# A change to a kernel

A Trainium2 kernel in Tile for eight cores. Each change is traced through the code before it is run; then its result is given, and at the end why.

## The inputs

From the reference program:

~~~python
kernel_name = 'mk_adj_preln_d1_adj_r2_890202'
_drawn_inputs = setup_float32
def setup_float32(seed: int=0):
    np.random.seed(seed)
    _w = jnp.asarray
    def _rec_inputs():
        import jax
        import jax.numpy as jnp
        _gk = jax.random.key(0)
        x = -0.0005207 + 1.001 * jax.random.normal(jax.random.fold_in(_gk, 1), (8192, 128), jnp.float32)
        _a = jax.random.bernoulli(jax.random.fold_in(_gk, 2), 0.000976562, (8192, 8192))
        _a = jnp.logical_or(_a, jnp.swapaxes(_a, -1, -2))
        _a = jnp.logical_or(_a, jnp.eye(8192, dtype=bool))
        _af = _a.astype(jnp.float32)
        _af = _af * jax.random.uniform(jax.random.fold_in(_gk, 3), (8192, 8192), jnp.float32, 0.05, 1)
        adj = _af
        return (x, adj)
    x, adj = _rec_inputs()
    def _L0_gnn_setup():
        import jax, jax.numpy as jnp
        import numpy as np
        N = 8192
        IN_DIM = 128
        OUT_DIM = 128
        def _message(X, A, W):
            deg = jnp.sum(A, axis=1, keepdims=True)
            A_norm = A / jnp.where(deg > 0, deg, 1.0)
            return A_norm @ X @ W
        key = jax.random.key(0)
        k1, k2, k3, k4 = jax.random.split(key, 4)
        X = jax.random.normal(k1, (N, IN_DIM), dtype=jnp.float32)
        A = jax.random.uniform(k2, (N, N), dtype=jnp.float32)
        W_in = jax.random.normal(k3, (IN_DIM, OUT_DIM), dtype=jnp.float32) / np.sqrt(IN_DIM)
        W_out = jax.random.normal(k4, (IN_DIM, OUT_DIM), dtype=jnp.float32) / np.sqrt(IN_DIM)
        return {'X': X, 'A': A, 'W_in': W_in, 'W_out': W_out}
    _L0_gnn_all = _L0_gnn_setup()
    _L0_gnn_in = {k: v for k, v in _L0_gnn_all.items() if k in ('W_in', 'W_out')}
    del _L0_gnn_all
    return {'x': x, 'adj': adj, 'L0_gnn_W_in': _L0_gnn_in['W_in'], 'L0_gnn_W_out': _L0_gnn_in['W_out']}
def setup_float32(seed=0):
    import zlib
    import numpy as np
    out = dict(_drawn_inputs(seed))
    spreads = {}
    factors = {}
    for name, (base, spread) in spreads.items():
        noise = np.random.default_rng([zlib.crc32(name.encode()), seed]).standard_normal(out[name].shape)
        drawn = base * np.exp(spread * noise) if base else spread * noise
        out[name] = jnp.asarray(drawn.astype(out[name].dtype))
    for name, factor in factors.items():
        out[name] = (out[name] * factor).astype(out[name].dtype)
    return out
def setup_inputs():
    return {k: jnp.asarray(v).astype(jnp.bfloat16) for k, v in setup_float32(0).items()}
~~~

## The kernel

This version passes the check below.

~~~python
import concourse.bass as bass
import concourse.tile as tile
from concourse import mybir
from concourse.masks import make_identity
from concourse.replica_groups import get_cc_xor_peer_info
from contextlib import ExitStack
FP32 = mybir.dt.float32
BF16 = mybir.dt.bfloat16
U32 = mybir.dt.uint32
ALU = mybir.AluOpType
ACTF = mybir.ActivationFunctionType
GROUPS = [list(range(8))]
EPS = 1e-5
W = 130
RING = 6
def input_shard_spec():
    return {}
def kernel(tc, ins, outs):
    nc = tc.nc
    x, adj = ins["x"], ins["adj"]
    w_in, w_out = ins["L0_gnn_W_in"], ins["L0_gnn_W_out"]
    out = outs[0]
    with ExitStack() as es:
        const = es.enter_context(tc.tile_pool(name="const", bufs=1))
        lpool = es.enter_context(tc.tile_pool(name="lpool", bufs=RING))
        tpool = es.enter_context(tc.tile_pool(name="tpool", bufs=2))
        spool = es.enter_context(tc.tile_pool(name="spool", bufs=3))
        zpool = es.enter_context(tc.tile_pool(name="zpool", bufs=2))
        ps = es.enter_context(
            tc.tile_pool(name="ps", bufs=1, space=bass.MemoryType.PSUM)
        )
        pid = nc.sync.partition_id()
        xs = const.tile([128, 4, 256], BF16, name="xs")
        xv = x[:, :].rearrange("(g k c q s) d -> c k g q (s d)", g=4, k=4, c=8, s=2)
        def load_x(eng, core, k):
            return eng.dma_start(
                out=xs[:, k, :],
                in_=xv[bass.ds(core, 1), k, :, :, :].rearrange("o g q e -> (o g) q e"),
            )
        wi = const.tile([128, 128], BF16, name="wi")
        wo = const.tile([128, 128], BF16, name="wo")
        epst = const.tile([128, 1], FP32, name="epst")
        nc.gpsimd.memset(epst[:], EPS)
        warm = const.tile([128, 1], FP32, name="warm")
        load_x(nc.sync, pid, 0)
        nc.scalar.activation(warm[:], epst[:], ACTF.Sqrt)
        av = adj[:, :].rearrange(
            "(a t c r s) (g k j) -> c t k g r s a j", a=4, t=4, c=8, s=2, g=4, k=4
        )
        lt = {}
        def load(kp, t2, behind=None):
            t = lpool.tile([128, 2, 4, 512], BF16, name="lt")
            lt[kp, t2] = t
            for g in range(4):
                last = nc.sync.dma_start(
                    out=t[32 * g : 32 * g + 32, :, :, :],
                    in_=av[bass.ds(pid, 1), t2, kp, g, :, :, :, :].rearrange(
                        "o r s a j -> (o r) s a j"
                    ),
                )
                if behind is not None:
                    follow(last, behind, "the first exchange goes ahead of the loads")
                    behind = None
        gran = [(kp, t2) for kp in range(4) for t2 in range(4)]
        load(*gran[0])
        load_x(nc.sync, pid, 1)
        load(*gran[1])
        idle = const.tile([128, 512], BF16, name="idle")
        nc.vector.memset(idle[:], 0.0)
        def keep_warm(n):
            pw = ps.tile([128, 512], FP32, name="z3")
            for _ in range(n):
                nc.tensor.matmul(
                    pw[:], lhsT=idle[:, 0:128], rhs=idle[:], start=True, stop=True
                )
        keep_warm(10)
        ident = const.tile([128, 128], BF16, name="ident")
        make_identity(nc, ident[:])
        sel = const.tile([128, 2, 4, 32], BF16, name="sel")
        for a in range(2):
            rows = slice(64 * a, 64 * a + 64)
            nc.gpsimd.tensor_copy(
                sel[rows, :, :, :],
                ident[rows, rows]
                .rearrange("p (j r) -> p j r", j=2)[:, :, None, :]
                .to_broadcast([64, 2, 4, 32]),
            )
        nc.gpsimd.dma_start(out=wi[:], in_=w_in[:, :])
        gall = const.tile([128, 4, 8, 2 * W], BF16, name="gall")
        zrecv = [const.tile([128, 8, 256], BF16, name=f"zrecv{k}") for k in range(4)]
        oall = const.tile([128, 4, 8, 256], BF16, name="oall")
        cs012 = const.tile([128, 8, 3, 2], FP32, name="cs012")
        cs3 = const.tile([128, 8, 2, 2], FP32, name="cs3")
        crecv012 = const.tile([128, 8, 3, 2], FP32, name="crecv012")
        crecv3 = const.tile([128, 8, 2, 2], FP32, name="crecv3")
        cc = es.enter_context(
            tc.collective(
                replica_groups=GROUPS,
                shared_outs=[gall[:], *[z[:] for z in zrecv], oall[:], crecv012[:], crecv3[:]],
                sems=14,
            )
        )
        st = const.tile([128, 8, 6], FP32, name="st")
        mv = const.tile([128, 8, 2], FP32, name="mv")
        rstd = const.tile([128, 8], FP32, name="rstd")
        hh = spool.tile([128, 2, 8, 128], BF16, name="scr")
        hn, hT = hh[:, 0, :, :], hh[:, 1, :, :]
        h4 = const.tile([128, 4, 8, 128], BF16, name="h4")
        gmine = const.tile([128, 4, 2, W], BF16, name="gmine")
        nc.gpsimd.memset(gmine[:, :, :, 128:130], 1.0)
        def stats(kp):
            for t in (2 * kp, 2 * kp + 1):
                d0 = 128 * (t % 2)
                nc.vector.bn_stats(st[:, t, :], xs[:, kp, d0 : d0 + 128])
            for t in (2 * kp, 2 * kp + 1):
                nc.vector.bn_aggr(mv[:, t, :], st[:, t, :])
        def root(t0, t1):
            return nc.scalar.activation(
                rstd[:, t0:t1], mv[:, t0:t1, 1], ACTF.Sqrt, bias=epst[:]
            )
        def recip(t0, t1):
            return nc.vector.reciprocal(rstd[:, t0:t1], rstd[:, t0:t1])
        def scale(kp, eng):
            for t in (2 * kp, 2 * kp + 1):
                d0 = 128 * (t % 2)
                last = eng.tensor_scalar(
                    hn[:, t, :],
                    xs[:, kp, d0 : d0 + 128],
                    mv[:, t, 0:1],
                    rstd[:, t : t + 1],
                    op0=ALU.subtract,
                    op1=ALU.mult,
                )
            return last
        pts, phs, pgs = {}, {}, {}
        def turn(kps, bank):
            pts[kps] = ps.tile([128, 2 * len(kps), 128], BF16, name=bank)
            for n, kp in enumerate(kps):
                for s in range(2):
                    nc.tensor.transpose(
                        pts[kps][:, 2 * n + s, :], hn[:, 2 * kp + s, :], ident[:]
                    )
        def spread(kp, banks):
            for half in range(2):
                phs[kp, half] = ps.tile([128, 2, 256], FP32, name=banks[half])
            for j in range(2):
                for half in range(2):
                    rows = slice(64 * half, 64 * half + 64)
                    nc.tensor.matmul(
                        phs[kp, half][:, j, :],
                        lhsT=sel[rows, j, :, :].rearrange("p g r -> p (g r)"),
                        rhs=hn[rows, 2 * kp : 2 * kp + 2, :].rearrange(
                            "p t d -> p (t d)"
                        ),
                        start=True,
                        stop=True,
                        tile_position=(64 * half, 0),
                    )
        def keep_columns(kps):
            nc.scalar.activation(
                hT[:, 2 * kps[0] : 2 * kps[-1] + 2, :], pts[kps][:], ACTF.Relu
            )
        def keep_rows(kp, a2, on_dve=False):
            dst = h4[:, 2 * a2 : 2 * a2 + 2, 2 * kp : 2 * kp + 2, :].rearrange(
                "p a t d -> p a (t d)"
            )
            if on_dve:
                nc.vector.tensor_scalar(dst, phs[kp, a2][:], 0.0, None, op0=ALU.max)
            else:
                nc.scalar.activation(dst, phs[kp, a2][:], ACTF.Relu)
        def project(kps, bank):
            pgs[kps] = ps.tile([128, len(kps), 2, 128], FP32, name=bank)
            for n, kp in enumerate(kps):
                for s in range(2):
                    nc.tensor.matmul(
                        pgs[kps][:, n, s, :],
                        lhsT=hT[:, 2 * kp + s, :],
                        rhs=wi[:],
                        start=True,
                        stop=True,
                    )
        def keep_projected(kps):
            nc.scalar.copy(
                gmine[:, kps[0] : kps[-1] + 1, :, 0:128], pgs[kps][:]
            )
        def follow(later, earlier, reason):
            tc.add_manual_dep(
                later.ins,
                earlier.ins.name,
                mybir.DependencyInfo(
                    mybir.DependencyClass.Sync, mybir.DependencyReason.DATA
                ),
                reason=reason,
            )
        def send_g(kp, behind=None):
            inc = cc.remote_dma_broadcast_einops(
                gall[:, kp, :, :],
                gmine[:, kp, :, :].rearrange("p s w -> p (s w)"),
                remote_sem=cc.sems[kp],
                repeat="R p f -> S p R f",
            )
            if behind is not None:
                follow(cc.last_trigger, behind, "the first loads go ahead of the exchange")
            cc.wait_inc(cc.sems[kp], inc, acquire=[gall[:, kp, :, :]])
        zb = {}
        tt = {}
        zs = {}
        yb = [None] * 3
        junk_a = const.tile([128, 1024], BF16, name="junk_a")
        junk_v = [const.tile([128, 512], BF16, name=f"junk_v{i}") for i in range(2)]
        xo = const.tile([128, 8, 128], FP32, name="xo")
        slot_of = {0: (2, 0), 1: (2, 1), 2: (0, 0), 3: (0, 1), 4: (1, 0), 5: (1, 1), 6: (0, 2), 7: (1, 2)}
        def y_of(i):
            bank, slot = slot_of[i]
            return yb[bank][:, slot, :]
        def do_z(kp, t2, ss=(0, 1)):
            if t2 == 0 and ss[0] == 0:
                zb[kp] = [ps.tile([128, 512], FP32, name=f"z{g}") for g in range(4)]
                zs[kp] = zpool.tile([128, 8, 256], BF16, name="zs")
            for s in ss:
                for a in range(4):
                    for g in range(4):
                        nc.tensor.matmul(
                            zb[kp][g][:],
                            lhsT=h4[32 * g : 32 * g + 32, a, 2 * t2 + s, :],
                            rhs=lt[kp, t2][32 * g : 32 * g + 32, s, a, :],
                            start=(t2 == 0 and s == 0 and a == 0),
                            stop=(t2 == 3 and s == 1 and a == 3),
                            tile_position=(32 * g, 0),
                        )
        def evac_z(kp):
            for g in range(4):
                dst = zs[kp][:, :, 64 * g : 64 * g + 64]
                src = zb[kp][g][:].rearrange("p (c j) -> p c j", c=8)
                if kp == 3 and g % 2 == 0:
                    nc.vector.tensor_copy(dst, src)
                else:
                    nc.scalar.copy(dst, src)
        def do_t(kp, t2):
            if t2 == 0:
                tt[kp] = tpool.tile([128, 8, 1024, 2], BF16, name="tt")
            src = (
                lt[kp, t2][:]
                .rearrange("p s a j -> p (s a j)")
                .bitcast(U32)
                .rearrange("p (a b c) -> p b a c", a=8, b=8)
            )
            dst = (
                tt[kp][:]
                .rearrange("p b i s -> p (b i s)")
                .bitcast(U32)
                .rearrange("p (b t a r) -> p t b a r", b=8, t=4, a=8)
            )
            for b in range(0, 8, 4):
                done = nc.vector.transpose(dst[:, t2, b : b + 4, :, :], src[:, b : b + 4, :, :])
            return done
        halved = {}
        def sum_at(kp, b, s, h):
            return cs012[:, b, kp, s : s + 1] if kp < 3 else cs3[:, b, s, h : h + 1]
        def rows_of(kp, h):
            return (0, 1024) if kp < 3 else (512 * h, 512 * h + 512)
        def halve(kp, bs, h=0):
            i0, i1 = rows_of(kp, h)
            half = (i1 - i0) // 2
            for b in bs:
                f = spool.tile([128, 512, 2], FP32, name="scr")
                nc.gpsimd.tensor_tensor(
                    f[:, 0:half, :],
                    tt[kp][:, b, i0 : i0 + half, :],
                    tt[kp][:, b, i0 + half : i1, :],
                    op=ALU.add,
                )
                halved[kp, b, h] = f[:, 0:half, :]
        def sum_on_act(kp, bs, h=0):
            i0, i1 = rows_of(kp, h)
            for b in bs:
                src = halved.get((kp, b, h), tt[kp][:, b, i0:i1, :])
                n = src.shape[1]
                for s in range(2):
                    junk = junk_a[:, n * (s % (1024 // n)) :][:, 0:n]
                    if (kp, b, h) in halved:
                        junk = src[:, :, s]
                    nc.scalar.activation(
                        junk,
                        src[:, :, s],
                        ACTF.Copy,
                        accum_out=sum_at(kp, b, s, h),
                    )
        def sum_on_dve(kp, bs, h=0):
            i0, i1 = rows_of(kp, h)
            half = (i1 - i0) // 2
            for b in bs:
                for s in range(2):
                    nc.vector.scalar_tensor_tensor(
                        junk_v[s][:, 0:half],
                        tt[kp][:, b, i0 : i0 + half, s],
                        1.0,
                        tt[kp][:, b, i0 + half : i1, s],
                        op0=ALU.mult,
                        op1=ALU.add,
                        accum_out=sum_at(kp, b, s, h),
                    )
        def send_z(kp):
            inc = cc.remote_dma_broadcast_einops(
                zrecv[kp][:],
                zs[kp][:],
                remote_sem=cc.sems[4 + kp],
                rearrange="R p S f -> S p R f",
            )
            cc.wait_inc(cc.sems[4 + kp], inc, acquire=[zrecv[kp][:]])
        def send_c(last):
            dst, src = (crecv3, cs3) if last else (crecv012, cs012)
            dst = dst[:].rearrange("p c k s -> p c (k s)")
            sem = cc.sems[13 if last else 12]
            inc = cc.remote_dma_broadcast_einops(
                dst,
                src[:].rearrange("p c k s -> p c (k s)"),
                remote_sem=sem,
                rearrange="R p S f -> S p R f",
            )
            cc.wait_inc(sem, inc, acquire=[dst])
        def do_y(kp, t2, tiles=(0, 1)):
            if yb[0] is None:
                for i in range(3):
                    yb[i] = ps.tile([128, 3, 129], FP32, name=f"y{i}")
            for b0 in (0, 4):
                for i in [2 * t2 + n for n in tiles]:
                    for b in range(b0, b0 + 4):
                        for s in range(2):
                            nc.tensor.matmul(
                                y_of(i),
                                lhsT=tt[kp][:, b, 128 * i : 128 * i + 128, s],
                                rhs=gall[:, kp, b, s * W : s * W + 129],
                                start=(kp == 0 and b == 0 and s == 0 and slot_of[i][1] == 0),
                                stop=(kp == 3 and b == 7 and s == 1),
                                skip_group_check=True,
                            )
        def guarded_reciprocal(dst, src, low):
            nc.vector.tensor_scalar(low, src, 0.0, None, op0=ALU.is_le)
            nc.vector.scalar_tensor_tensor(
                dst, src, 0.0, low, op0=ALU.max, op1=ALU.add
            )
            nc.vector.reciprocal(dst, dst)
        rc = const.tile([128, 8], FP32, name="rc")
        rr = const.tile([128, 8], FP32, name="rr")
        low = const.tile([128, 8], FP32, name="low")
        cdeg = const.tile([128, 8], FP32, name="cdeg")
        def do_rc(last):
            if last:
                some, src, axis = (
                    slice(6, 8),
                    crecv3[:].rearrange("p c s h -> p s c h"),
                    mybir.AxisListType.XY,
                )
                dst = cdeg[:, some]
            else:
                some, src, axis = (
                    slice(0, 6),
                    crecv012[:].rearrange("p c k s -> p k s c"),
                    mybir.AxisListType.X,
                )
                dst = cdeg[:, some].rearrange("p (k s) -> p k s", k=3)
            nc.vector.tensor_reduce(dst, src, axis=axis, op=ALU.add)
            guarded_reciprocal(rc[:, some], cdeg[:, some], low[:, some])
        zsum = const.tile([128, 3, 256], BF16, name="zsum")
        zpart = const.tile([128, 4, 256], BF16, name="zpart")
        def reduce_z(kp):
            zr = zrecv[kp]
            f4 = spool.tile([128, 4, 256], FP32, name="scr")
            nc.gpsimd.tensor_tensor(
                f4[:], zr[:, 0:4, :], zr[:, 4:8, :], op=ALU.add
            )
            nc.gpsimd.tensor_tensor(
                f4[:, 0:2, :], f4[:, 0:2, :], f4[:, 2:4, :], op=ALU.add
            )
            nc.gpsimd.tensor_tensor(
                zsum[:, kp, :], f4[:, 0, :], f4[:, 1, :], op=ALU.add
            )
        def reduce_last():
            zr = zrecv[3]
            nc.gpsimd.tensor_tensor(
                zpart[:], zr[:, 0:4, :], zr[:, 4:8, :], op=ALU.add
            )
        def do_xo(kp):
            if kp % 2 == 0:
                pzs[kp // 2] = ps.tile([128, 4, 128], FP32, name="m")
            pz = pzs[kp // 2]
            parts = [zpart[:, c, :] for c in range(4)]
            if kp < 3:
                parts = [zsum[:, kp, :]]
            for s in range(2):
                for c, part in enumerate(parts):
                    nc.tensor.matmul(
                        pz[:, 2 * (kp % 2) + s, :],
                        lhsT=part.rearrange("p (m s) -> p s m", s=2)[:, s, :],
                        rhs=wo[:],
                        start=(c == 0),
                        stop=(c == len(parts) - 1),
                    )
        pzs = {}
        def keep_xo(kp):
            for s in range(2):
                nc.vector.scalar_tensor_tensor(
                    xo[:, 2 * kp + s, :],
                    pzs[kp // 2][:, 2 * (kp % 2) + s, :],
                    rc[:, 2 * kp + s : 2 * kp + s + 1],
                    xs[:, kp, 128 * s : 128 * s + 128],
                    op0=ALU.mult,
                    op1=ALU.add,
                )
        ov = out[:, :].rearrange("(g k c q s) d -> k g q c (s d)", g=4, k=4, c=8, s=2)
        def finish_tiles(kp, tiles=(0, 1)):
            if len(tiles) == 2:
                two = slice(2 * kp, 2 * kp + 2)
                bank, slot = slot_of[2 * kp]
                guarded_reciprocal(
                    rr[:, two], yb[bank][:, slot : slot + 2, 128], low[:, two]
                )
            for s in tiles:
                i = 2 * kp + s
                if len(tiles) == 1:
                    guarded_reciprocal(
                        rr[:, i : i + 1], y_of(i)[:, 128:129], low[:, i : i + 1]
                    )
                nc.vector.scalar_tensor_tensor(
                    oall[:, kp, 0, 128 * s : 128 * s + 128],
                    y_of(i)[:, 0:128],
                    rr[:, i : i + 1],
                    xo[:, i, :],
                    op0=ALU.mult,
                    op1=ALU.add,
                )
        def finish(kp):
            for arm in tc.SwitchCoreId([mybir.EngineType.Pool], n=512):
                rank = arm.logical % 8
                if rank == 0:
                    arrivals = 0
                    for r in range(1, 8):
                        to = get_cc_xor_peer_info(
                            arm.logical + r, r, node_id_4=arm.node_id_4
                        )
                        arrivals += bin(to.peer_dma_mask).count("1")
                    cc.wait_inc(
                        cc.sems[8 + kp], arrivals, acquire=[oall[:, kp, 1:8, :]]
                    )
                else:
                    to = get_cc_xor_peer_info(
                        arm.logical, rank, node_id_4=arm.node_id_4
                    )
                    cc.remote_dma(
                        oall[:, kp, rank, :],
                        oall[:, kp, 0, :],
                        remote_sem=cc.sems[8 + kp],
                        pid=to.peer_pid,
                        routing_id=to.peer_routing_id,
                        dma_engine_mask=to.peer_dma_mask,
                    )
        def write_out():
            with tc.If(pid == 0):
                for kp in range(4):
                    for g in range(4):
                        nc.sync.dma_start(
                            out=ov[kp, g, :, :, :],
                            in_=oall[32 * g : 32 * g + 32, kp, :, :],
                        )
        es.enter_context(
            tc.manual_schedule(
                engines={
                    mybir.EngineType.PE,
                    mybir.EngineType.DVE,
                    mybir.EngineType.Activation,
                    mybir.EngineType.Pool,
                }
            )
        )
        def step_sums(kp, projected=None):
            halve(kp, (5,))
            evac_z(kp)
            if projected:
                keep_projected(projected)
            send_z(kp)
            halve(kp, (6, 7))
            if kp == 2:
                reduce_z(1)
            sum_on_dve(kp, (0, 1, 2))
            sum_on_act(kp, (3, 5, 4, 6, 7))
            if kp == 2:
                send_c(False)
            if kp != 1:
                reduce_z(kp)
        stats(0)
        root(0, 2)
        recip(0, 2)
        scale(0, nc.vector)
        spread(0, ("y0", "m"))
        keep_rows(0, 0)
        keep_rows(0, 1, True)
        turn((0,), "y1")
        keep_columns((0,))
        keep_warm(3)
        project((0,), "y2")
        keep_projected((0,))
        stats(1)
        root(2, 4)
        send_g(0, recip(2, 4))
        first = scale(1, nc.vector)
        load_x(nc.sync, pid, 2)
        load_x(nc.sync, pid, 3)
        for n in range(2, 16):
            load(*gran[n], behind=first if n == 2 else None)
        nc.gpsimd.dma_start(out=wo[:], in_=w_out[:, :])
        do_t(0, 0)
        do_z(0, 0)
        spread(1, ("y0", "m"))
        turn((1,), "y1")
        keep_rows(1, 0)
        keep_rows(1, 1)
        keep_columns((1,))
        stats(2)
        stats(3)
        root(4, 8)
        recip(4, 8)
        scale(2, nc.vector)
        scale(3, nc.vector)
        do_t(0, 1)
        do_z(0, 1)
        project((1,), "y1")
        keep_projected((1,))
        do_y(0, 0, (0,))
        spread(2, ("y0", "m"))
        keep_rows(2, 0)
        keep_rows(2, 1)
        do_y(0, 0, (1,))
        turn((2, 3), "y1")
        keep_columns((2, 3))
        do_y(0, 1)
        spread(3, ("y1", "m"))
        keep_rows(3, 0)
        keep_rows(3, 1)
        send_g(1, do_t(0, 2))
        do_t(0, 3)
        do_z(0, 2)
        do_z(0, 3)
        project((2, 3), "m")
        do_y(0, 2, (0,))
        do_y(0, 2, (1,))
        do_y(0, 3)
        step_sums(0, (2, 3))
        send_g(2, do_t(1, 0))
        do_t(1, 1)
        do_z(1, 0)
        do_z(1, 1)
        do_t(1, 2)
        do_z(1, 2)
        do_y(1, 0)
        send_g(3, do_t(1, 3))
        do_z(1, 3)
        step_sums(1)
        do_y(1, 1)
        do_y(1, 2)
        do_y(1, 3)
        do_t(2, 0)
        do_t(2, 1)
        do_z(2, 0)
        do_z(2, 1)
        do_t(2, 2)
        do_z(2, 2)
        do_y(2, 0)
        do_t(2, 3)
        do_z(2, 3)
        step_sums(2)
        do_y(2, 1)
        do_y(2, 2)
        do_t(3, 0)
        do_t(3, 1)
        do_z(3, 0)
        do_z(3, 1)
        do_t(3, 2)
        do_z(3, 2)
        sum_on_dve(3, (0, 1))
        sum_on_act(3, (2, 3, 4, 5, 6, 7))
        do_t(3, 3)
        do_z(3, 3)
        evac_z(3)
        send_z(3)
        do_y(2, 3, (0,))
        do_xo(0)
        do_xo(1)
        do_rc(False)
        keep_xo(0)
        keep_xo(1)
        do_y(3, 0)
        finish_tiles(0)
        finish(0)
        sum_on_act(3, (4, 5, 6, 7), 1)
        sum_on_dve(3, (0, 1, 2, 3), 1)
        do_y(3, 1)
        do_xo(2)
        finish_tiles(1)
        finish(1)
        send_c(True)
        reduce_last()
        do_y(3, 2)
        keep_xo(2)
        finish_tiles(2)
        finish(2)
        do_y(3, 3, (0,))
        do_y(2, 3, (1,))
        do_xo(3)
        do_rc(True)
        keep_xo(3)
        finish_tiles(3, (0,))
        do_y(3, 3, (1,))
        finish_tiles(3, (1,))
        finish(3)
        write_out()
~~~

## The check

Each version is built for the chip and then run in the instruction-level simulator with its race detector on. The run must end, and the outputs must be finite and agree with the reference within bounds. A version can fail by a data race, a semaphore race, a deadlock, NaN or inf, wrong values, a read of memory that it has not written, or a refusal by the build. The simulator fills memory that was never written with NaN and refuses most reads of bytes that still belong to an earlier tile. Tile gives a tile its slot at its first write; tiles of one tag take their slots in the order in which the code first writes them, while other ready work may be reordered; a deadlock over slots is found when the kernel is built.

## Change 1, to the kernel above

~~~diff
--- before.py
+++ after.py
@@ -89,9 +89,9 @@
         gall = const.tile([128, 4, 8, 2 * W], BF16, name="gall")
         zrecv = [const.tile([128, 8, 256], BF16, name=f"zrecv{k}") for k in range(4)]
         oall = const.tile([128, 4, 8, 256], BF16, name="oall")
-        cs012 = const.tile([128, 8, 3, 2], FP32, name="cs012")
+        cs012 = const.tile([128, 8, 4, 2], FP32, name="cs012")
         cs3 = const.tile([128, 8, 2, 2], FP32, name="cs3")
-        crecv012 = const.tile([128, 8, 3, 2], FP32, name="crecv012")
+        crecv012 = const.tile([128, 8, 4, 2], FP32, name="crecv012")
         crecv3 = const.tile([128, 8, 2, 2], FP32, name="crecv3")
         cc = es.enter_context(
             tc.collective(
@@ -256,9 +256,9 @@
             return done
         halved = {}
         def sum_at(kp, b, s, h):
-            return cs012[:, b, kp, s : s + 1] if kp < 3 else cs3[:, b, s, h : h + 1]
+            return cs012[:, b, kp + h, s : s + 1] if kp < 3 else cs3[:, b, h, s : s + 1]
         def rows_of(kp, h):
-            return (0, 1024) if kp < 3 else (512 * h, 512 * h + 512)
+            return (0, 1024) if kp < 2 else (512 * h, 512 * h + 512)
         def halve(kp, bs, h=0):
             i0, i1 = rows_of(kp, h)
             half = (i1 - i0) // 2
@@ -346,21 +346,22 @@
         low = const.tile([128, 8], FP32, name="low")
         cdeg = const.tile([128, 8], FP32, name="cdeg")
         def do_rc(last):
-            if last:
-                some, src, axis = (
-                    slice(6, 8),
-                    crecv3[:].rearrange("p c s h -> p s c h"),
-                    mybir.AxisListType.XY,
-                )
-                dst = cdeg[:, some]
-            else:
-                some, src, axis = (
-                    slice(0, 6),
-                    crecv012[:].rearrange("p c k s -> p k s c"),
-                    mybir.AxisListType.X,
-                )
-                dst = cdeg[:, some].rearrange("p (k s) -> p k s", k=3)
-            nc.vector.tensor_reduce(dst, src, axis=axis, op=ALU.add)
+            halves, k = (crecv3[:], 3) if last else (crecv012[:, :, 2:4, :], 2)
+            nc.vector.tensor_reduce(
+                cdeg[:, 2 * k : 2 * k + 2],
+                halves.rearrange("p c h s -> p s c h"),
+                axis=mybir.AxisListType.XY,
+                op=ALU.add,
+            )
+            some = slice(6, 8)
+            if not last:
+                some = slice(0, 6)
+                nc.vector.tensor_reduce(
+                    cdeg[:, 0:4].rearrange("p (k s) -> p k s", k=2),
+                    crecv012[:, :, 0:2, :].rearrange("p c k s -> p k s c"),
+                    axis=mybir.AxisListType.X,
+                    op=ALU.add,
+                )
             guarded_reciprocal(rc[:, some], cdeg[:, some], low[:, some])
         zsum = const.tile([128, 3, 256], BF16, name="zsum")
         zpart = const.tile([128, 4, 256], BF16, name="zpart")
@@ -473,21 +474,6 @@
                 }
             )
         )
-        def step_sums(kp, projected=None):
-            halve(kp, (5,))
-            evac_z(kp)
-            if projected:
-                keep_projected(projected)
-            send_z(kp)
-            halve(kp, (6, 7))
-            if kp == 2:
-                reduce_z(1)
-            sum_on_dve(kp, (0, 1, 2))
-            sum_on_act(kp, (3, 5, 4, 6, 7))
-            if kp == 2:
-                send_c(False)
-            if kp != 1:
-                reduce_z(kp)
         stats(0)
         root(0, 2)
         recip(0, 2)
@@ -521,7 +507,7 @@
         root(4, 8)
         recip(4, 8)
         scale(2, nc.vector)
-        scale(3, nc.vector)
+        scale(3, nc.gpsimd)
         do_t(0, 1)
         do_z(0, 1)
         project((1,), "y1")
@@ -531,8 +517,6 @@
         keep_rows(2, 0)
         keep_rows(2, 1)
         do_y(0, 0, (1,))
-        turn((2, 3), "y1")
-        keep_columns((2, 3))
         do_y(0, 1)
         spread(3, ("y1", "m"))
         keep_rows(3, 0)
@@ -541,11 +525,20 @@
         do_t(0, 3)
         do_z(0, 2)
         do_z(0, 3)
+        turn((2, 3), "m")
+        halve(0, (5,))
+        evac_z(0)
+        keep_columns((2, 3))
+        send_z(0)
+        halve(0, (6, 7))
+        sum_on_dve(0, (0, 1, 2))
+        sum_on_act(0, (3,))
+        do_y(0, 2)
+        do_y(0, 3)
         project((2, 3), "m")
-        do_y(0, 2, (0,))
-        do_y(0, 2, (1,))
-        do_y(0, 3)
-        step_sums(0, (2, 3))
+        keep_projected((2, 3))
+        sum_on_act(0, (5, 4, 6, 7))
+        reduce_z(0)
         send_g(2, do_t(1, 0))
         do_t(1, 1)
         do_z(1, 0)
@@ -555,7 +548,13 @@
         do_y(1, 0)
         send_g(3, do_t(1, 3))
         do_z(1, 3)
-        step_sums(1)
+        halve(1, (5,))
+        evac_z(1)
+        send_z(1)
+        halve(1, (6, 7))
+        sum_on_dve(1, (0, 1, 2))
+        sum_on_act(1, (3, 5, 4, 6, 7))
+        reduce_z(1)
         do_y(1, 1)
         do_y(1, 2)
         do_y(1, 3)
@@ -563,43 +562,52 @@
         do_t(2, 1)
         do_z(2, 0)
         do_z(2, 1)
+        sum_on_dve(2, (0,))
+        sum_on_act(2, (1, 2, 3, 4, 5, 6, 7))
         do_t(2, 2)
         do_z(2, 2)
         do_y(2, 0)
         do_t(2, 3)
         do_z(2, 3)
-        step_sums(2)
+        evac_z(2)
+        send_z(2)
+        sum_on_dve(2, (0, 1, 2, 3), 1)
+        sum_on_act(2, (4, 5, 6, 7), 1)
+        send_c(False)
+        reduce_z(2)
         do_y(2, 1)
         do_y(2, 2)
         do_t(3, 0)
         do_t(3, 1)
         do_z(3, 0)
         do_z(3, 1)
+        sum_on_dve(3, (0, 1))
+        sum_on_act(3, (4, 5, 6, 7))
         do_t(3, 2)
         do_z(3, 2)
-        sum_on_dve(3, (0, 1))
-        sum_on_act(3, (2, 3, 4, 5, 6, 7))
+        sum_on_dve(3, (2, 3))
+        do_xo(0)
+        do_xo(1)
         do_t(3, 3)
         do_z(3, 3)
+        do_rc(False)
         evac_z(3)
         send_z(3)
         do_y(2, 3, (0,))
-        do_xo(0)
-        do_xo(1)
-        do_rc(False)
+        do_y(3, 0)
         keep_xo(0)
-        keep_xo(1)
-        do_y(3, 0)
+        sum_on_act(3, (4, 5, 6, 7), 1)
+        sum_on_dve(3, (0, 1), 1)
         finish_tiles(0)
         finish(0)
-        sum_on_act(3, (4, 5, 6, 7), 1)
-        sum_on_dve(3, (0, 1, 2, 3), 1)
+        keep_xo(1)
+        sum_on_dve(3, (2, 3), 1)
         do_y(3, 1)
+        reduce_last()
+        send_c(True)
         do_xo(2)
         finish_tiles(1)
         finish(1)
-        send_c(True)
-        reduce_last()
         do_y(3, 2)
         keep_xo(2)
         finish_tiles(2)
~~~

### Trace

1. Hunks in order.
 - `cs012` and `crecv012` grow from [128,8,3,2] to [128,8,4,2] FP32.
 - `sum_at` indexes `kp + h`; `cs3` swaps its h and s axes; `rows_of` halves kp 2 as well as kp 3.
 - `do_rc` is rewritten as one XY reduction of the halved chunk plus an X reduction of chunks 0 and 1.
 - `step_sums` is deleted and written out inline.
 - `scale(3, nc.gpsimd)` moves one writer of `hn` to Pool.
 - `turn((2, 3), "m")` moves from bank y1 to m, after `do_z(0, 3)`; `project((2, 3))` moves after `do_y(0, 3)`; `reduce_z(1)` moves into step 1.
 - Sums of kp 2 are split over halves without `halve`; the tail is reordered (`do_xo(0)`, `do_xo(1)`, `do_rc(False)`, `keep_xo(1)`, `reduce_last`, `send_c(True)`).

2. SBUF space, bytes per partition. Pools: lt 6×8192 = 49152, tt 2×32768 = 65536, scr 3×4096 = 12288, zs 2×4096 = 8192; together 135168. Constants: xs 2048, wi and wo 512, epst and warm 64 if rounded to 32 each, idle 1024, ident 256, sel 512, gall 16640, zrecv 16384, oall 16384, the four c tiles 256+128+256+128 = 768, st/mv/rstd 288, h4 8192, gmine 2080, junk_a 2048, junk_v 2048, xo 4096, rc/rr/low/cdeg 128, zsum 1536, zpart 2048; together 77056. Total 212224 against about 208 KiB, the usable figure on the Trainium skill's SBUF page. About 600 bytes remain, with the growth of 128 already counted. Any hidden allocation by the collective is not printed. The named tiles fit.

3. Are all cells of `cs012` written before `send_c(False)`? kp 0: DVE b 0–2, ACT 3, then 5, 4, 6, 7, into column 0. kp 1: the same eight into column 1. kp 2, h 0: DVE 0, ACT 1–7, column 2. kp 2, h 1: DVE 0–3, ACT 4–7, column 3. Each for s 0 and 1: 8×4×2 cells, none twice. `cs3[:, b, h, s : s + 1]`: h 0 from DVE (0,1), ACT (4..7), DVE (2,3); h 1 from ACT (4..7), DVE (0,1), DVE (2,3). All precede `send_c(True)`. Both tiles are complete.

4. Do the kp 2 half sums read only transposed rows? `dst` splits tt per b as (t a r) with 8×32 per t, so i = 256·t + …. h 0 is rows 0–511, t 0 and 1, written by `do_t(2, 0)` and `do_t(2, 1)` just before. h 1 is rows 512–1023, read after `do_t(2, 3)`. On DVE half = 256, rows 0–255 plus 256–511. On ACT n = 512 and junk_a is taken at 0 and 512, within 1024. No unwritten row is read.

5. `do_rc`. Last: `crecv3` as p s c h over XY gives [128,2] into `cdeg[:, 6:8]`, matching the swapped layout. First: `crecv012[:, :, 2:4, :]` gives [128,2] into cdeg 4:6; columns 0:2 as p k s c over X give [128,2,2] into cdeg 0:4. `some` is 0:6, all six written before `guarded_reciprocal`. FP32 throughout. The flattened send has f = 8 on both source and destination. Sums keep the values they had.

6. `scale(3, nc.gpsimd)`: operands are `hn` and `xs` in SBUF, `mv` and `rstd` as FP32 [128,1] pointers. The Trainium skill bars GPSIMD from PSUM, and none is here. mv comes from `stats(3)`, rstd 6:8 from `recip(4, 8)` on DVE, both earlier; Tile puts the semaphores. Readers `spread(3)` and `turn((2, 3))` come later. On Pool it sits behind the wait of `send_g(0)`; every peer's `send_g(0)` needs only chunk 0 work and `recip(2, 4)`, so that wait ends without chunk 3.

7. PSUM tags, one slot each. m: `spread(3)` writes phs[3,1], freed by `keep_rows(3, 1)`; then pts of `turn((2, 3), "m")`, 4×128 BF16 = 1024 bytes, freed by `keep_columns((2, 3))`; then pgs, 2048 bytes, one bank, freed by `keep_projected((2, 3))`; then pzs[0]. PE issues them in that order, and ACT issues the matching readers in that order. y1: project(1), spread(3), then yb[1], first written by `do_y(0, 2)` at i = 4. keep_rows(3,0) precedes on ACT. `do_y(0, 2)` with both tiles starts with i = 4, b 0, start true; i = 5 has start false, so bank bits are cleared once. No bank is reused early.

8. Tag scr, three slots: can `halve(0, (6, 7))` hang, now that `project((2, 3))` still reads hT of `hh`? hh, f5 and f6 fill the slots; f7 waits for hh or f5. hh is freed by PE's `project((2, 3))`, behind `do_y(0, 2)` and `do_y(0, 3)`, which need `gall` 0 and tt 0. hT 4–7 comes from `keep_columns((2, 3))`, on ACT ahead of any sum of a halved tile. PE and ACT up to `keep_projected` need nothing from Pool after f6. So hh frees, f7 is written, ACT sums 5, 4, 6, 7, and those release slots for f4 of `reduce_z(0)`. Does Pool withhold something while it waits? `send_z(0)` is already triggered. No cycle.

9. Later scr users: kp 1 writes f5, f6, f7, f4 in order, each freed by an earlier ACT sum or Pool op. ACT sums 5 before 7, and f7 finds a slot from the kp 0 tiles at latest. kp 2 has no halves, so `halved.get` returns the tt slice. `reduce_z(1)` now follows the kp 1 sums; its wait needs peers' `send_z(1)`, which needs their `evac_z(1)`.

10. Tail, tag m: `do_xo(0)` and `do_xo(1)` fill pzs[0] from zsum 0 and 1, reduced two steps before. `do_xo(2)` opens pzs[1] and needs `keep_xo(0)` and `keep_xo(1)`. DVE: `keep_xo(0)`, sums, `finish_tiles(0)`, `keep_xo(1)`. `finish_tiles(0)` needs `do_y(3, 0)`, which PE issues before `do_xo(2)`. `do_rc(False)` precedes both keeps. It closes without a cycle.

11. Does `do_rc(False)` on DVE, ahead of the DVE half of `evac_z(3)`, block across cores? It needs peers' `send_c(False)`, whose sources end with the kp 2 sums and whose Pool position is behind `send_z(2)`. None of that depends on any core's `evac_z(3)`. Later, rank 0's Pool in `finish(0)` waits on peers' `finish_tiles(0)`; those need crecv012, gall 3 and zrecv 0, all sent before `finish(0)`, including by rank 0. `reduce_last` waits for zrecv 3, sent by every core before its `finish(0)`. `send_c(True)` now comes ahead of `finish(1)`, after its sums on ACT and DVE, which wait on no `finish`. Semaphore numbers and wait counts are unchanged: cc.sems 12 and 13 each still carry one exchange.

12. Remaining order. `finish_tiles(1)` reads xo 2 and 3, written by `keep_xo(1)` before it; `do_xo(3)` still follows `reduce_last` and `keep_xo(3)` follows `do_rc(True)`. tt[2] needs tt[0] freed: sums and `do_y(0, 3)` precede `do_t(2, 0)`. tt[3] takes the slot of tt[1], freed by `do_y(1, 3)`; `do_y(2, 3, (1,))` holds only the other slot. `sum_on_act(2, …)` ahead of `evac_z(2)` only delays ACT.

13. Weighing: no fault was found. The riskiest access is f7's slot in step 8, where a tile is asked for before the last reader of `hh` in code order; it closes with `keep_columns((2, 3))` standing on ACT before the sums and `project((2, 3))` on PE needing nothing from Pool after f6. The remaining doubt is the roughly 600 spare bytes and Pool's handling of the pointer-scalar form. The forecast is a pass.

Verdict before the run: it passes the check (chance of passing: 84 in 100).

### Result

The version passed the check.

## Why change 1 passed

A near version deadlocked:

~~~text
concourse.bass_interp.DeadlockException: Deadlock detected!
Tile m_624 (needed by I-625, InstMatmult from kernel.py::175) is waiting for a slot of tag 'm' (without tag= or offset=, a tile's tag is its name) of pool 'ps' (bufs=1); all of that tag's slots are held by m_555.
Tile scr_640 (needed by I-641, InstTensorTensor from kernel.py::267) is waiting for a slot of tag 'scr' (without tag= or offset=, a tile's tag is its name) of pool 'spool' (bufs=3); all of that tag's slots are held by scr_171, scr_629, scr_638.
[cut]
~~~

From that version to this one:

~~~diff
--- before.py
+++ after.py
@@ -475,20 +475,4 @@
             )
         )
-        def step_sums(kp, projected=None):
-            halve(kp, (5,))
-            evac_z(kp)
-            if projected:
-                keep_columns(projected)
-            send_z(kp)
-            halve(kp, (6, 7))
-            sum_on_dve(kp, (0, 1, 2))
-            if projected:
-                sum_on_act(kp, (3,))
-                keep_projected(projected)
-                sum_on_act(kp, (5, 4, 6, 7))
-                reduce_z(kp)
-                return
-            sum_on_act(kp, (3, 5, 4, 6, 7))
-            reduce_z(kp)
         stats(0)
         root(0, 2)
@@ -543,8 +527,17 @@
         do_z(0, 3)
         turn((2, 3), "m")
+        halve(0, (5,))
+        evac_z(0)
+        keep_columns((2, 3))
+        send_z(0)
+        halve(0, (6, 7))
+        sum_on_dve(0, (0, 1, 2))
+        sum_on_act(0, (3,))
         do_y(0, 2)
         do_y(0, 3)
         project((2, 3), "m")
-        step_sums(0, (2, 3))
+        keep_projected((2, 3))
+        sum_on_act(0, (5, 4, 6, 7))
+        reduce_z(0)
         send_g(2, do_t(1, 0))
         do_t(1, 1)
@@ -556,5 +549,11 @@
         send_g(3, do_t(1, 3))
         do_z(1, 3)
-        step_sums(1)
+        halve(1, (5,))
+        evac_z(1)
+        send_z(1)
+        halve(1, (6, 7))
+        sum_on_dve(1, (0, 1, 2))
+        sum_on_act(1, (3, 5, 4, 6, 7))
+        reduce_z(1)
         do_y(1, 1)
         do_y(1, 2)
~~~

The place most likely to break is bank m. `turn((2, 3), "m")` fills its only slot, and `project((2, 3), "m")` needs that slot next. The slot is freed only when `keep_columns((2, 3))` has read it, and that call also writes the `hT` columns that `project` reads. This version writes `keep_columns((2, 3))` before `project((2, 3), "m")`, so the order is turn, evacuate, project, and `keep_projected((2, 3))` frees the bank again.

The near version called `project((2, 3), "m")` before `step_sums(0, (2, 3))`, which holds `keep_columns(projected)`. In that code order the projection reads `hT` first, so the write of `hT` must wait for it, while the projection's tile waits for the slot that this write would free. The message names that wait: m_624, needed by an InstMatmult, with the slot held by m_555, likely the `turn` tile.

The line on scr_640 likely follows from this. The stuck `project` keeps `hh` alive, and the ACT sums of the halved tiles stand behind the stuck `keep_columns`. Here both drain, so the last tile of `halve(0, (6, 7))` gets a slot.

The rule, from the check's text and the message, is that a one-slot tag must be released by something that does not depend on its next tile.

On a chip. No chip run of this version is shown, and a pass in the simulator leaves that open.

The trace in hindsight. The forecast was right. Steps 7 and 8 decided it: step 7 gives the order on bank m, and step 8 shows that `hh` drains.

Step 6 is false in "sits behind the wait of `send_g(0)`": `cc.wait_inc` there executes nothing and holds no engine; later accesses of `gall[:, 0, :, :]` wait. Step 11 is false likewise in "rank 0's Pool in `finish(0)` waits". Step 10 is false in "zsum 0 and 1, reduced two steps before": `reduce_z(0)` stands in step 0, three steps before `do_xo(0)`.

The pass settles, for the build and the simulator, the space left over (about 600 bytes by step 2) and `scale(3, nc.gpsimd)`, both of which step 13 left open. Step 2 left the collective's own allocation unseen.

To carry over. When a tile of a one-slot PSUM tag is moved, check that the instruction that empties it stands in the code before the first write of the tag's next tile, above all where that instruction also produces the next tile's operand.
